# A change to a kernel

A Trainium2 kernel in raw Bass. Each change is traced through the code before it is run; then its result is given, and at the end why.

## The inputs

From the reference program:

~~~python
kernel_name = 'mk_early_fusion_d1_tok_img512_r4_4e34ba'
~~~

The reference program's inputs, by name, type and shape:

~~~text
x: float32 [8, 518, 518, 3]
txt: float32 [8, 77, 128]
L0_tok_conv_w: float32 [16, 16, 15, 128]
L0_tok_conv_b: float32 [128]
L0_tok_gamma: float32 [128]
L0_tok_beta: float32 [128]
L0_tok_dense_w: float32 [128, 128]
L0_tok_dense_b: float32 [128]
L0_attn_W_in: float32 [128, 1536]
L0_attn_b_in: float32 [1536]
L0_attn_W_out: float32 [512, 128]
L0_attn_b_out: float32 [128]
L0_ffn_pos_w: float32 [128, 1, 3]
L0_ffn_pos_b: float32 [128]
L0_ffn_qkv_w: float32 [384, 128]
L0_ffn_qkv_b: float32 [384]
L0_ffn_wo_w: float32 [128, 128]
L0_ffn_wo_b: float32 [128]
~~~

## The kernel

This version passes the check below. Parts that the changes do not touch are left out, as marked.

~~~python
from contextlib import ExitStack
import concourse.bass as bass
from concourse import mybir
B, IMG, CH = 8, 518, 3
P, D = 16, 128
G = (IMG - P) // P + 1
TXT = 77
L = G * G + TXT
NT = (L + 127) // 128
NPT = G * G // 128
LP = NT * 128
LAST = L - (NT - 1) * 128
U = P + 2
UV = U * CH
KU = 2 * UV
NK = U // 2
HA, DK = 8, 64
NP = HA // 2
HF, DF = 8, 16
TOK_EPS, EPS = 1e-3, 1e-5
NEG = -2.0 ** 127
FAR = -2.0 ** 100
MASK = -1.0e9
SHIFTS = [(1, 1), (1, 0), (1, 2), (0, 1), (2, 1)]
Q_PARTS = [0, 0, 1, 1, 0, 2, 1, 2]
K_PARTS = [0, 1, 0, 1, 2, 0, 2, 1]
class Heap:
    def __init__(self, items=()):
        self.items = sorted(items)
    def push(self, item):
        a, lo, hi = self.items, 0, len(self.items)
        while lo < hi:
            mid = (lo + hi) // 2
            if a[mid] < item:
                lo = mid + 1
            else:
                hi = mid
        a.insert(lo, item)
    def pop(self):
        return self.items.pop(0)
    def __bool__(self):
        return bool(self.items)
    def first(self):
        return self.items[0]
HALF = 512
MAIN = 2 * HALF
TAIL = L - MAIN
TILES = HF * NT
BATCH = 4
BATCHES = TILES // BATCH
SLOTS = BATCH + 1
X_SLOTS = 2
STACKS = 3
QUARTER = TILES // 4
PB_SLOTS = 4
PT_SLOTS = 4
BANKS = 3
WG = [list(range(g, min(g + 4, NT))) for g in range(0, NT, 4)]
def pieces(i):
    width = min(128 * (i + 1), L)
    return [(a, min(a + HALF, width)) for a in range(0, width, HALF)]
def groups(i):
    return [[(k, hh) for k in range(i + 1)[2 * g:2 * g + 2] for hh in range(2)] for g in range((i + 2) // 2)]
def last_turn(i, j):
    return min(2 * j + 1, len(groups(i)) - 1)
def x_slot(c, i):
    return 0 if i == 0 else 1 + (c * (NPT - 1) + i - 1) % X_SLOTS
UNIT = [(c, p, i) for c in range(B) for p in range(NP) for i in range(NT)]
FILL = [(*u, j) for u in UNIT for j in range(len(pieces(u[2])))]
WIDE = [f for f in FILL if f[3] < 2]
TURNED = [(*u, g) for u in UNIT for g in range(len(groups(u[2])))]
UNIT_NO, FILL_NO, WIDE_NO, TURNED_NO = ({e: n for n, e in enumerate(x)} for x in (UNIT, FILL, WIDE, TURNED))
OTHER = [(c, i) for c in range(B) for i in range(1, NPT)]
STEP = 6.3
IMAGE = TILES * STEP
class Plan:
    def __init__(self):
        self.events, self.later, self.bank_of, self.use_of = {}, {}, {}, {}
    def add(self, engine, us, due, event, *behind, opens=None, closes=None, lag=0.12, long=False):
        assert event not in self.events, event
        self.events[event] = [engine, us, due, list(behind), opens, closes, lag, long]
    def arrange(self):
# ... lines 83 to 99 left out
        while done < len(events):
# ... lines 101 to 103 left out
            for g in order:
# ... lines 105 to 107 left out
                while ready[g]:
                    item = ready[g].pop()
                    e = item[2]
                    _g, us, due, _b, opens, closes, lag, long = events[e]
                    if opens is not None and opens not in owner:
                        able = [b for b in range(BANKS) if free[b] is not None and free[b] <= now + 1e-9]
                        if not able or (long and opened is not None):
                            passed.append(item)
                            continue
# ... lines 117 to 126 left out
                if chosen is None:
                    continue
                _g, us, due, _b, opens, closes, lag, long = events[chosen]
                order[g].append(chosen)
                busy[g] = now + us
                self.spent[g] += us
                self.end[chosen] = now + us
                done += 1
                if long and opens == opened and closes:
                    opened = None
                if closes is not None and opens is None:
                    free[owner[closes]] = now + us + lag
                    tick.push(now + us + lag)
                tick.push(now + us)
                for f in follow.get(chosen, ()):
                    left[f] -= 1
                    self.later[f] = max(self.later.get(f, 0.0), now + us + (lag if events[f][0] != g or lag > 1 else 0.06))
                    if left[f] == 0:
                        count += 1
                        soon.push((self.later[f], count, f))
            times = [t for t in busy.values() if t > now + 1e-9]
            if soon:
                times.append(soon.first()[0])
            while tick and tick.first() <= now + 1e-9:
                tick.pop()
            if tick:
                times.append(tick.first())
            times = [t for t in times if t > now + 1e-9]
            assert times or done == len(events)
# ... lines 156 to 158 left out
def make_plan():
    plan = Plan()
    add = plan.add
    def group(event, us, due, evac, evac_us, *behind, evac_engine="ACT", evac_behind=()):
        add("PE", us, due, event, *behind, *evac_behind, opens=event)
        add(evac_engine, evac_us, due + 1.0, evac, event, *evac_behind, closes=event)
    for c in range(B):
        s0 = c * IMAGE
        c0 = s0 - IMAGE
        t0 = c0 - 30 * STEP
        for i in range(NPT):
            due = t0 + i * 3.0 * STEP
            if i == 0:
                prior = [("turn_x", c - 1, 0, 2)] if c else []
            else:
                n = OTHER.index((c, i)) - X_SLOTS
                prior = [("turn_x", *OTHER[n], 2)] if n >= 0 else []
            add("SP", 0.9, due - 60, ("load_x", c, i), *prior, lag=5.0)
            for j, ks in enumerate(WG):
                group(("turn_x", c, i, j), 0.16 * len(ks), due, ("copy_x", c, i, j), 0.15 + 0.11 * len(ks),
                      ("load_x", c, i), *([("turn_x", c, i, j - 1)] if j else []), evac_behind=[("conv", c, i - 1, j)] if i else [("conv", c - 1, NPT - 1, j)] if c else [])
            for j, ks in enumerate(WG):
                add("PE", 0.31 * len(ks), due + 2, ("conv", c, i, j), ("copy_x", c, i, j),
                    *([("conv", c, i, j - 1)] if j else [("turn_z", c - 1, i // 4)] if c else []), opens=("conv", c, i), closes=(j == 2), long=True)
            add("ACT", 0.27, due + 3, ("copy_y", c, i), ("conv", c, i, 2),
                *([("turn_z", c - 1, i // 4)] if c else []), closes=("conv", c, i))
            add("DVE", 0.45, due + 4, ("stat_t", c, i), ("copy_y", c, i))
        due = t0 + 25 * STEP
        add("DVE", 0.2, due, ("var_t", c), *[("stat_t", c, i) for i in range(NPT)])
        add("ACT", 0.45, due, ("ln_t", c), ("var_t", c))
        add("DVE", 1.0, due, ("newton_t", c), ("ln_t", c), *([("normal_t", c - 1, NPT - 1)] if c else []))
        for i in range(NPT):
            add("POOL", 0.38, due + 1, ("normal_t", c, i), ("newton_t", c))
        for g in range(2):
# ... lines 193 to 196 left out
            add("POOL", 1.25, due + 4, ("bias_h", c, g), ("copy_h", c, g))
        add("SP", 0.1, due, ("load_txt", c), *([("add_res", c - 1, 2)] if c else []), lag=3.0)
        for i in range(NT):
            add("DVE", 0.45, due + 5, ("stat_1", c, i), ("bias_h", c, i // 4) if i < NPT else ("load_txt", c))
# ... lines 201 to 203 left out
        for i in range(NT):
            add("POOL", 0.38, due + 6, ("normal_1", c, i), ("newton_1", c), *[("dense", c, g) for g in range(2)],
                *([("turn_2", c - 1, i // 4)] if c else []))
        for g, ts in enumerate(WG):
            group(("turn_1", c, g), 0.16 * len(ts), due + 7, ("copy_1", c, g), 0.15 + 0.11 * len(ts),
                  *[("normal_1", c, i) for i in ts],
# ... lines 210 to 214 left out
        def fill_due(n):
            return c0 + 1 * STEP + n * pace
        last_fill = [f for f in fills if f[1] == NP - 1][-1]
        for p in range(NP):
            mine = [n for n, f in enumerate(fills) if f[1] == p]
            due = fill_due(mine[0]) - 8
            before_p = (c, p - 1) if p else (c - 1, NP - 1)
            two_back = divmod(c * NP + p - 2, NP)
            add("SP", 0.3, due - 40, ("load_w", c, p), *([("proj", *two_back, s, g) for s in range(3) for g in range(3)]
                                                       if two_back[0] >= 0 else []), lag=3.0)
            for s in range(3):
                for g in range(3):
                    prior = []
                    if before_p[0] >= 0:
                        if s < 2:
                            prior = [("scores", *[f for f in FILL if f[:2] == before_p][-1])]
                        else:
                            prior = [("sum_causal", *[t for t in TURNED if t[:2] == before_p][-1])]
                        if p == 0 and s < 2:
                            prior += [("split3", c - 1, s)]
                    group(("proj", c, p, s, g), 1.15 if g < 2 else 0.3, due + (10 if s == 2 else g * 1.0),
                          ("keep_p", c, p, s, g), 0.65 if g < 2 else 0.37, ("copy_1", c, g), ("load_w", c, p), evac_behind=prior)
            for n in mine:
                f = fills[n]
# ... lines 239 to 262 left out
                if diagonal:
                    J = j
# ... lines 265 to 286 left out
        due = c0 + 58 * STEP
# ... lines 288 to 329 left out
            def tile(back):
                return ((n - back) // TILES, (n - back) % TILES)
# ... lines 332 to 340 left out
                *([("add", *tile(2))] if n >= 2 else []))
# ... lines 342 to 367 left out
        due = s0 + IMAGE + 3 * STEP
# ... lines 369 to 378 left out
PLAN = make_plan()
ORDER = PLAN.arrange()
NTH = {}
# ... lines 382 to 386 left out
def nth(*event):
    return NTH[event]
def image_tile(c, t, back):
    return (c * TILES + t - back) // TILES, (c * TILES + t - back) % TILES
def build(nc, x, txt, conv_w, conv_b, gamma, beta, dense_w, dense_b, W_in, b_in, W_out, b_out,
          pos_w, pos_b, qkv_w, qkv_b, wo_w, wo_b, out):
    f32, bf16 = mybir.dt.float32, mybir.dt.bfloat16
    ALU = mybir.AluOpType
    ACT = mybir.ActivationFunctionType
    AX = mybir.AxisListType
    ctx = ExitStack()
    with ctx:
        def sb(name, shape, dt=f32):
            return ctx.enter_context(nc.sbuf_tensor(name, shape, dt))
        def sem(name):
            return ctx.enter_context(nc.semaphore(name))
        ident = sb("ident", [128, 128])
        ident_b = sb("ident_b", [128, 128], bf16)
        mask_b = sb("mask_b", [128, 128], bf16)
        Wf = sb("Wf", [128, NK, D])
        gW = sb("gW", [D, D])
        dbB = sb("dbB", [128, D])
# ... lines 409 to 415 left out
        WT = sb("WT", [D, 4, D])
        X = sb("X", [128, 1 + X_SLOTS, U * UV])
        XT = sb("XT", [128, NK * 128])
        Wp = sb("Wp", [D, 2, 3, 2 * DK])
        HN = sb("HN", [128, NPT, D])
        H = sb("H", [128, NT, D])
# ... lines 422 to 424 left out
        PB = sb("PB", [128, PB_SLOTS, 2, HALF])
        PBt = sb("PBt", [128, 2, TAIL])
        PTc = sb("PTc", [128, PT_SLOTS, HALF])
        OT = sb("OT", [128, NP, LP])
# ... lines 429 to 432 left out
        A = sb("A", [128, 3, L])
        E1 = sb("E1", [128, 2, L])
        PT = sb("PT", [128, SLOTS, LP])
        VF_W = NT * HF * (DF + 1)
# ... lines 437 to 443 left out
        guess = sb("guess", [128, 3, NT])
        newton = sb("newton", [128, 3, NT])
        rstd = sb("rstd", [128, 3, NT])
        shift = sb("shift", [128, 3, NT])
        negmax = sb("negmax", [128, 2, 3, 2])
        newmax = sb("newmax", [128, 2])
        gaps = sb("gaps", [128, 2, 2, 2])
        fix = sb("fix", [128, 2, 2, 2])
        rowsum = sb("rowsum", [128, 2, 3, 2])
        sums = sb("sums", [128, 2, 2, 2])
        rinv = sb("rinv", [128, 2, 2])
        top = sb("top", [128, 3, 16])
        negtop = sb("negtop", [128, 3])
        stage = stack[:, :, :, :, :].rearrange("p n a h t -> p (n a h t)").bitcast(f32)
        fold = stage[:, 0:5 * NK * D].rearrange("p (s t d) -> p s t d", s=5, t=NK)
        rawT = stage[:, 0:4 * D].rearrange("p (s d) -> p s d", s=4)
        dW = A[:, 0, 0:D]
        columns = E1[:, :, :].rearrange("p a t -> p (a t)")[:, 0:6 * 128].rearrange("p (s n) -> p s n", s=6)
        Vp = qk[:, 2, :].rearrange("p (t d) -> p t d", t=NT)
        parts = OT[:, :, :].rearrange("p a t -> p (a t)")[:, 0:3 * LP].bitcast(bf16).rearrange(
            "p (a s t) -> p a s t", a=2, s=3)
        qkf = qk[:, 0:2, :]
        zT = X1[:, :, :].rearrange("p t d -> p (t d)")
        Oc = x2T[:, :].rearrange("p (t d) -> p t d", t=NT)
        OcT = xpT
        LN = {"t": 0, "1": 1, "2": 2}
        def Vf_of(rows, k, h):
            o = (k * HF + h) * (DF + 1)
            return Vf[0:rows, o:o + 32]
        def chunk(c, p, i, j):
            if j == 2:
                return PBt[:, :, :]
            a, z = pieces(i)[j]
            return PB[:, WIDE_NO[c, p, i, j] % PB_SLOTS, :, 0:z - a]
        def span(g):
            return slice(HALF * g, min(HALF * g + HALF, LP))
        logit_ps = ctx.enter_context(nc.psum_tensor("logit_ps", [128, 3 * HALF], f32))
        score_ps = ctx.enter_context(nc.psum_tensor("score_ps", [128, 2 * HALF], f32))
        bank_ps = [ctx.enter_context(nc.psum_tensor(f"bank_ps{b}", [128, HALF], f32)) for b in range(BANKS)]
        score_v = score_ps[:, :].rearrange("p (h n) -> p h n", h=2)
        scratch = nc.dram_tensor("qk_parts", (2, 2, 3, D, LP), bf16, kind="Internal").ap()
        w_loaded = sem("w_loaded")
        fold_loaded = sem("fold_loaded")
        zeroed = sem("zeroed")
        cleared = sem("cleared")
        consts = sem("consts")
        setup_v = sem("setup_v")
        setup_g = sem("setup_g")
        setup_pe = sem("setup_pe")
        setup_done = sem("setup_done")
        x_loaded = [sem(f"x_loaded{i}") for i in range(1 + X_SLOTS)]
        txt_loaded = sem("txt_loaded")
        wp_loaded = [sem("wp_loaded0"), sem("wp_loaded1")]
# ... lines 497 to 537 left out
        def bank(group):
            return bank_ps[PLAN.bank_of[group]]
        def claim(group):
            b, use = PLAN.bank_of[group], PLAN.use_of[group]
            if use > 0:
                nc.tensor.wait_ge(bank_free[b], use)
            return bank_ps[b]
        def done(group):
            return bank_done[PLAN.bank_of[group]]
        def free(group):
            return bank_free[PLAN.bank_of[group]]
        def filled(eng, group):
            eng.wait_ge(bank_done[PLAN.bank_of[group]], PLAN.use_of[group] + 1)
            return bank_ps[PLAN.bank_of[group]]
        def copied(eng, *of):
            for b in range(BANKS):
                uses = [PLAN.use_of[group] + 1 for group in of if PLAN.bank_of[group] == b]
                if uses:
                    eng.wait_ge(bank_free[b], max(uses))
        conv_v = conv_w.rearrange("h w c d -> w c h d")
        FIRST_LOADS, ALL_LOADS = 16, 18
        ctx.enter_context(nc.allow_non_contiguous_dma(reason="columns of biases, once"))
        block = ctx.enter_context(nc.Block())
        @block.sync
        def _(sp):
            def load(dst, src):
                sp.dma_start(dst, src).then_inc(w_loaded, 16)
            load(dW, dense_w)
            load(cols[:, 0:1], gamma.rearrange("(p o) -> p o", o=1))
            load(cols[:, 1:2], beta.rearrange("(p o) -> p o", o=1))
            load(cols[:, 2:5], pos_w.rearrange("p o k -> p (o k)"))
            load(cols[:, 5:6], pos_b.rearrange("(p o) -> p o", o=1))
            load(fqkv[:, :], qkv_b.rearrange("(s p) -> p s", p=D))
            for dst, src in ((dbB, dense_b), (boutB, b_out), (woB, wo_b)):
                load(dst[:, :], src.rearrange("(o n) -> o n", o=1).broadcast_to((128, D)))
            for hh in range(2):
                for s in range(3):
                    load(bqkv[DK * hh:DK * hh + DK, :, s],
                         b_in.rearrange("(p h s d) -> h s d p", p=NP, h=2, s=3)[hh, s])
            load(Wo1[:, :, :], W_out.rearrange("(t p) n -> p t n", p=128))
            sp.wait_ge(zeroed, 2)
            for s, (du, dv) in enumerate(SHIFTS):
                for par in range(2):
                    ph0 = (par - du) % 2
                    t0 = (ph0 + du) // 2
                    for c in range(CH):
                        first = par * UV + dv * CH + c
                        sp.dma_start(fold[first:first + CH * (P - 1) + 1:CH, s, t0:t0 + P // 2, :],
                                     conv_v[:, CH * s + c, ph0::2, :]).then_inc(fold_loaded, 16)
            sp.dma_start(Wf[KU:KU + 1, 0, :], conv_b.rearrange("(o n) -> o n", o=1)).then_inc(fold_loaded, 16)
            x_flat = x.rearrange("b h w c -> b (h w c)")
            win_v = W_in.rearrange("c (p h s d) -> p s c h d", p=NP, h=2, s=3)
            def patches(b, row, rows, j0, j1, e0):
                start = x_flat[b].offset + (row * IMG * CH + j0 * P * CH - CH + e0)
                return bass.AP(x.tensor, start, [[P * CH, j1 - j0], [IMG * CH, rows], [1, UV - e0]])
            sp.wait_ge(cleared, 6)
            first_raw = True
            for e in ORDER["SP"]:
                event, c, *of = e
                if event == "load_x":
                    i, = of
                    s = x_slot(c, i)
                    if i == 0 and c > 0:
                        filled(sp, ("turn_x", c - 1, 0, 2))
                    elif i > 0 and OTHER.index((c, i)) >= X_SLOTS:
                        filled(sp, ("turn_x", *OTHER[OTHER.index((c, i)) - X_SLOTS], 2))
                    for r in range(4):
                        row = P * (4 * i + r) - 1
                        u0 = 1 if row < 0 else 0
                        dst = X[32 * r:32 * r + 32, s, :].rearrange("p (u e) -> p u e", u=U)
                        sp.dma_start(dst[1:G, u0:U, :], patches(c, row + u0, U - u0, 1, G, 0)
                                     ).then_inc(x_loaded[s], 16)
                        sp.dma_start(dst[0:1, u0:U, CH:UV], patches(c, row + u0, U - u0, 0, 1, CH)
                                     ).then_inc(x_loaded[s], 16)
                elif event == "load_txt":
                    if c > 0:
                        copied(sp, ("res", c - 1, 2))
                    sp.dma_start(H[0:TXT, NT - 1, :], txt[c]).then_inc(txt_loaded, 16)
                elif event == "load_w":
                    p, = of
                    n = c * NP + p
                    if n >= 2:
                        c2, p2 = divmod(n - 2, NP)
                        for s in range(3):
                            for g in range(3):
                                filled(sp, ("proj", c2, p2, s, g))
                    for s in range(3):
                        sp.dma_start(Wp[:, n % 2, s, :].rearrange("c (h d) -> c h d", h=2), win_v[p, s]
                                     ).then_inc(wp_loaded[n % 2], 16)
                elif event == "save":
                    sp.wait_ge(split_done, nth("split3", c, 0))
                    sp.wait_ge(split_done, nth("split3", c, 1))
                    if c >= 2:
                        n = 4 * (c - 2) + 3
                        sp.wait_ge(stacked[n % STACKS], 256 * (n // STACKS + 1))
                    for a in range(2):
                        sp.dma_start(scratch[c % 2, a].rearrange("s d t -> d s t"), parts[:, a]).then_inc(saved, 16)
                elif event == "stack":
                    quarter, = of
                    n = 4 * c + quarter
                    hs = slice(HF // 4 * quarter, HF // 4 * quarter + HF // 4)
                    sp.wait_ge(saved, 32 * (c + 1))
                    if n >= STACKS:
                        c0, q0 = divmod(n - STACKS, 4)
                        sp.wait_ge(logit_done, nth("logits", c0, QUARTER * (q0 + 1) - 1))
                    else:
                        sp.wait_ge(setup_pe, 2)
                    for a, which in enumerate((Q_PARTS, K_PARTS)):
                        for r, s in enumerate(which):
                            sp.dma_start(stack[DF * r:DF * r + DF, n % STACKS, a, :, :],
                                         scratch[c % 2, a, s].rearrange("(h d) t -> d h t", h=HF)[:, hs, :]
                                         ).then_inc(stacked[n % STACKS], 16)
                elif event == "store":
                    copied(sp, *[("outp", c, g) for g in range(3)])
                    sp.dma_start(out[c, 0:NPT * 128, :].rearrange("(t p) d -> p t d", p=128),
                                 H1[:, c % 2, 0:NPT, :]).then_inc(stored[c % 2], 16)
                    sp.dma_start(out[c, NPT * 128:L, :], H1[0:LAST, c % 2, NT - 1, :]).then_inc(stored[c % 2], 16)
                if first_raw and event == "load_w" and (c, *of) == (0, 0):
                    first_raw = False
                    sp.wait_ge(setup_g, 4)
                    load(rawT[:, 0:3, :], qkv_w.rearrange("(s p) n -> p s n", p=128))
                    load(rawT[:, 3, :], wo_w)
            for half in range(2):
                sp.wait_ge(stored[half], B // 2 * 32)
        @block.gpsimd
        def _(pool):
            nc.gpsimd.memset(stage[:, 0:5 * NK * D], 0.0).then_inc(zeroed, 1)
            nc.gpsimd.memset(Wf[:, 0, :], 0.0).then_inc(zeroed, 1)
            pool.wait_ge(zeroed, 2)
            nc.gpsimd.memset(ident[:, :], 0.0).then_inc(cleared, 1)
            nc.gpsimd.memset(mask_b[:, :], 0.0).then_inc(cleared, 1)
            nc.gpsimd.memset(X[:, :, :], 0.0).then_inc(cleared, 1)
            nc.gpsimd.memset(H[:, NT - 1, :], 0.0).then_inc(cleared, 1)
            nc.gpsimd.memset(xpT[:, :], 0.0).then_inc(cleared, 1)
            nc.gpsimd.memset(Vf[:, :], 1.0).then_inc(cleared, 1)
            nc.gpsimd.memset(XT[:, 0:128], 1.0).then_inc(cleared, 1)
            pool.wait_ge(cleared, 7)
# ... lines 675 to 679 left out
            nc.gpsimd.tensor_copy(ident_b[:, :], ident[:, :]).then_inc(consts, 1)
            pool.wait_ge(fold_loaded, 16 * 31)
            nc.gpsimd.tensor_tensor(Wf[0:KU], fold[0:KU, 0], fold[0:KU, 1], ALU.add).then_inc(setup_g, 1)
            for s in range(2, 5):
                pool.wait_ge(setup_g, s - 1)
                nc.gpsimd.tensor_tensor(Wf[0:KU], Wf[0:KU], fold[0:KU, s], ALU.add).then_inc(setup_g, 1)
            pool.wait_ge(setup_g, 4)
            pool.wait_ge(setup_done, 4)
            small = [0]
            def settle(ins):
                ins.then_inc(total_g, 1)
                small[0] += 1
                pool.wait_ge(total_g, small[0])
            def rows_of(tile_row):
                return tile_row.unsqueeze(1)
            for e in ORDER["POOL"]:
                event, c, *of = e
                if event in ("normal_t", "normal_1", "normal_2"):
                    i, = of
                    k = LN[event[-1]]
                    pool.wait_ge(rstd_known[k], nth("newton_" + event[-1], c))
                    if event == "normal_1" and i == 0:
                        for g in range(2):
                            filled(pool, ("dense", c, g))
                    src = HN[:, i, :] if k == 0 else H[:, i, :] if k == 1 else H1[:, c % 2, i, :]
                    dst = HN[:, i, :] if k == 0 else X1[:, i, :]
                    nc.gpsimd.tensor_scalar(dst, src, rstd[:, k, i:i + 1], shift[:, k, i:i + 1], ALU.mult, ALU.add
                                            ).then_inc(normal[k], 1)
                elif event == "bias_h":
# ... lines 709 to 793 left out
        def _(pe):
            def chunks(start, width):
                cuts = [start] + [x for x in range(HALF, 3 * HALF, HALF) if start < x < start + width] + [start + width]
                return list(zip(cuts, cuts[1:]))
            def turn(where, srcs):
                for j, src in enumerate(srcs):
                    w = src.shape[-1]
                    last = nc.tensor.transpose(where[0:w, 128 * j:128 * j + 128], src, ident[:, :])
                return last
            pe.wait_ge(consts, 3)
            pe.wait_ge(setup_v, 3)
            nc.tensor.matmul(score_ps[:, 0:D], columns[:, 0, :], dW, start=True, stop=True)
            for q in range(NP):
                last = nc.tensor.matmul(score_ps[:, HALF:HALF + D], columns[:, 1 + q, :], Wo1[:, q, :],
                                        start=(q == 0), stop=(q == NP - 1))
            last.then_inc(setup_pe, 1)
            pe.wait_ge(w_loaded, 16 * ALL_LOADS)
            for s in range(4):
                last = nc.tensor.transpose(logit_ps[:, D * s:D * s + D], rawT[:, s, :], ident[:, :])
            last.then_inc(setup_pe, 1)
            pe.wait_ge(setup_done, 3)
            nc.tensor.matmul(bank_ps[0][:, 0:D], columns[:, 5, :], WT[:, 3, :], start=True, stop=True
                             ).then_inc(setup_pe, 1)
            pe.wait_ge(setup_done, 4)
            pe.wait_ge(setup_g, 4)
            pe.wait_ge(cleared, 7)
            for e in ORDER["PE"]:
                event, c, *of = e
                if event == "turn_x":
                    i, j = of
                    where = claim(e)
                    s = x_slot(c, i)
                    if j == 0:
                        loads = c + 1 if i == 0 else OTHER.index((c, i)) // X_SLOTS + 1
                        pe.wait_ge(x_loaded[s], 128 * loads)
                    turn(where, [X[:, s, KU * k:KU * k + KU] for k in WG[j]]).then_inc(done(e), 1)
                elif event == "conv":
                    i, j = of
                    group = ("conv", c, i)
                    where = claim(group) if j == 0 else bank(group)
                    copied(pe, ("turn_x", c, i, j))
                    for k in WG[j]:
                        rows = KU + 1 if k == 0 else KU
                        last = nc.tensor.matmul(where[:, 0:D], XT[0:rows, 128 * k:128 * k + 128], Wf[0:rows, k, :],
                                                start=(k == 0), stop=(k == NK - 1))
                    if j == len(WG) - 1:
                        last.then_inc(done(group), 1)
                elif event == "turn_z":
                    g, = of
                    where = claim(e)
                    pe.wait_ge(normal[0], max(nth("normal_t", c, i) for i in WG[g]))
                    turn(where, [HN[:, i, :] for i in WG[g]]).then_inc(done(e), 1)
                elif event == "dense":
                    g, = of
                    where = claim(e)
                    copied(pe, ("turn_z", c, g))
                    for q, i in enumerate(WG[g]):
                        last = nc.tensor.matmul(where[:, 128 * q:128 * q + 128], zT[:, 128 * i:128 * i + 128], gW[:, :],
                                                start=True, stop=True)
                    last.then_inc(done(e), 1)
                elif event in ("turn_1", "turn_2"):
# ... lines 855 to 859 left out
                elif event == "proj":
# ... lines 861 to 866 left out
                    if s < 2:
                        cs = span(g)
                        last = nc.tensor.matmul(where[:, 0:cs.stop - cs.start], w, xT[:, cs], start=True, stop=True)
                    else:
                        for q, i in enumerate(WG[g]):
                            last = nc.tensor.matmul(where[:, 128 * q:128 * q + 128], xT[:, 128 * i:128 * i + 128], w,
                                                    start=True, stop=True)
                    last.then_inc(done(e), 1)
                elif event == "scores":
                    p, i, j = of
                    if i % 4 == 0 and j == 0:
                        copied(pe, ("proj", c, p, 0, i // 4))
                    if i % 4 == 0 and j == i // 4:
                        copied(pe, ("proj", c, p, 1, j))
                    if FILL_NO[(c, *of)] > 0:
# ... lines 882 to 884 left out
                    for hh in range(2):
                        rows = slice(DK * hh, DK * hh + DK)
                        last = nc.tensor.matmul(score_v[:, hh, 0:z - a], qk[rows, 0, 128 * i:128 * i + 128],
                                                qk[rows, 1, a:z], start=True, stop=not diagonal)
                    if diagonal:
                        d = 128 * i - a
                        for hh in range(2):
                            last = nc.tensor.matmul(score_v[:, hh, d:z - a], ident_b[:, :], mask_b[:, 0:z - a - d],
                                                    start=False, stop=True)
                    last.then_inc(score_done, 1)
                elif event == "turn_causal":
# ... lines 896 to 900 left out
                elif event == "sum_causal":
# ... lines 902 to 904 left out
                    copied(pe, ("turn_causal", c, p, i, g))
                    if i % 4 == 0 and g == i // 2:
                        copied(pe, ("proj", c, p, 2, i // 4))
                    if c > 0 and (p, i, g) == (0, 0, 0):
# ... lines 909 to 929 left out
                elif event == "fqk":
# ... lines 931 to 933 left out
                    cs = span(g)
                    nc.tensor.matmul(where[:, 0:cs.stop - cs.start], WT[:, s, :], xpT[:, cs], start=True, stop=True
                                     ).then_inc(done(e), 1)
                elif event == "fv":
                    g, = of
                    where = claim(e)
                    pe.wait_ge(pos_done, c + 1)
                    for q, i in enumerate(WG[g]):
                        last = nc.tensor.matmul(where[:, 128 * q:128 * q + 128], xpT[:, 128 * i:128 * i + 128],
                                                WT[:, 2, :], start=True, stop=True)
                    last.then_inc(done(e), 1)
                elif event == "logits":
# ... lines 946 to 953 left out
                    for c0, c1 in chunks(0, L):
                        last = nc.tensor.matmul(logit_ps[:, c0:c1], stack[:, quarter % STACKS, 0, h % 2, 128 * i:128 * i + 128],
                                                stack[:, quarter % STACKS, 1, h % 2, c0:c1], start=True, stop=True)
                    last.then_inc(logit_done, 1)
                elif event == "turn_sparse":
# ... lines 959 to 986 left out
                elif event == "turn_o":
                    g, = of
                    where = claim(e)
                    pe.wait_ge(mixed, c + 1)
                    turn(where, [Oc[:, t, :] for t in WG[g]]).then_inc(done(e), 1)
                elif event == "outp":
                    g, = of
                    where = claim(e)
                    copied(pe, ("turn_o", c, g))
                    for q, t in enumerate(WG[g]):
                        last = nc.tensor.matmul(where[:, 128 * q:128 * q + 128], OcT[:, 128 * t:128 * t + 128],
                                                WT[:, 3, :], start=True, stop=True)
                    last.then_inc(done(e), 1)
        @block.scalar
        def _(act):
            nc.scalar.preload_act_table_set("natural_log_exp_and_others")
            for e in ORDER["ACT"]:
                event, c, *of = e
                if event == "copy_x":
                    i, j = of
                    group = ("turn_x", c, i, j)
                    where = filled(act, group)
                    w = 128 * len(WG[j])
                    nc.scalar.copy(XT[0:KU, HALF * j:HALF * j + w], where[0:KU, 0:w]).then_inc(free(group), 1)
                elif event == "copy_y":
                    i, = of
                    group = ("conv", c, i)
                    where = filled(act, group)
                    nc.scalar.copy(HN[:, i, :], where[:, 0:D]).then_inc(free(group), 1)
                elif event in ("ln_t", "ln_1", "ln_2"):
                    k = LN[event[-1]]
# ... lines 1018 to 1023 left out
                elif event == "copy_z":
                    g, = of
                    group = ("turn_z", c, g)
                    where = filled(act, group)
                    if c > 0 and g == 0:
                        act.wait_ge(resid_x, c)
                    nc.scalar.copy(zT[:, span(g)], where[:, :]).then_inc(free(group), 1)
# ... lines 1031 to 1038 left out
                elif event in ("copy_1", "copy_2"):
# ... lines 1040 to 1042 left out
                    cs = span(g)
                    dst = xT if event == "copy_1" else x2T
                    nc.scalar.copy(dst[:, cs], where[:, 0:cs.stop - cs.start]).then_inc(free(group), 1)
                elif event == "keep_p":
                    p, s, g = of
                    group = ("proj", c, p, s, g)
                    where = filled(act, group)
                    cs = span(g)
                    if c > 0 and p == 0 and s < 2 and g == 0:
                        act.wait_ge(split_done, nth("split3", c - 1, s))
                    if s < 2:
# ... lines 1054 to 1058 left out
                elif event == "exp_part":
                    p, i, j = of
                    u = UNIT_NO[c, p, i]
                    act.wait_ge(rowmax, nth("rowmax", c, p, i, j))
                    if j == 0 and u >= 2:
                        act.wait_ge(inverted, nth("invert", *UNIT[u - 2]))
                    if j < 2 and WIDE_NO[(c, *of)] >= PB_SLOTS:
                        oc, op, oi, oj = WIDE[WIDE_NO[(c, *of)] - PB_SLOTS]
                        filled(act, ("turn_causal", oc, op, oi, last_turn(oi, oj)))
                    elif j == 2 and u >= NT:
                        filled(act, ("turn_causal", *UNIT[u - NT], 4))
                    w = chunk(c, p, i, j)
# ... lines 1071 to 1139 left out
                elif event == "keep_o":
                    b, = of
                    group = ("back", c, b)
                    where = filled(act, group)
                    if c > 0 and b == 0:
                        act.wait_ge(mixed, c)
                    nc.scalar.copy(Os[:, BATCH * b:BATCH * b + BATCH, :],
                                   where[:, 0:128].rearrange("p (g e) -> p g e", g=BATCH)[:, :, 0:DF + 1]
                                   ).then_inc(free(group), 1)
                elif event == "copy_o":
                    g, = of
                    group = ("turn_o", c, g)
                    where = filled(act, group)
                    cs = span(g)
                    nc.scalar.copy(OcT[:, cs], where[:, 0:cs.stop - cs.start]).then_inc(free(group), 1)
        @block.vector
        def _(dve):
            dve.wait_ge(w_loaded, 16 * FIRST_LOADS)
            nc.vector.tensor_copy(columns[:, 0, :], cols[:, 1:2].broadcast_to((D, 128))).then_inc(setup_v, 1)
            for q in range(NP):
                last = nc.vector.tensor_copy(columns[:, 1 + q, :], bqkv[:, q, 2:3].broadcast_to((128, 128)))
            last.then_inc(setup_v, 1)
            nc.vector.tensor_copy(columns[:, 5, :], fqkv[:, 2:3].broadcast_to((128, 128))).then_inc(setup_v, 1)
            nc.vector.tensor_scalar(gW[:, :], dW, cols[:, 0:1], None, ALU.mult).then_inc(setup_v, 1)
            nc.vector.tensor_scalar(bqkv[:, :, 0], bqkv[:, :, 0], DK ** -0.5, None, ALU.mult).then_inc(setup_v, 1)
            nc.vector.tensor_scalar(fqkv[:, 0:1], fqkv[:, 0:1], D ** -0.5, None, ALU.mult).then_inc(setup_v, 1)
            nc.vector.tensor_scalar(posw1[:, :], cols[:, 3:4], 1.0, None, ALU.add).then_inc(setup_v, 1)
            dve.wait_ge(setup_v, 7)
            dve.wait_ge(setup_pe, 1)
            nc.vector.tensor_tensor(dbB[:, :], score_ps[:, 0:D], dbB[:, :], ALU.add).then_inc(setup_done, 1)
            nc.vector.tensor_tensor(boutB[:, :], score_ps[:, HALF:HALF + D], boutB[:, :], ALU.add
                                    ).then_inc(setup_done, 1)
            dve.wait_ge(setup_pe, 2)
# ... lines 1173 to 1177 left out
            def settle(ins):
                ins.then_inc(ln_v, 1)
                small["ln"] += 1
                dve.wait_ge(ln_v, small["ln"])
            for e in ORDER["DVE"]:
# ... lines 1183 to 1220 left out
                elif event == "rowmax":
# ... lines 1222 to 1225 left out
                    if j == 0:
                        nc.vector.reduce_max(negmax[:, s, 0, :], score_v[:, :, 0:z - a], AX.X, negate=True
                                             ).then_inc(rowmax, 1)
                    else:
                        nc.vector.reduce_max(newmax[:, :], score_v[:, :, 0:z - a], AX.X, negate=True
                                             ).then_inc(max_v, 1)
                        small["max"] += 1
# ... lines 1233 to 1294 left out
                elif event == "add_out":
# ... lines 1296 to 1300 left out
                    rows = H1[:, c % 2, t0:t1, :].rearrange("p t d -> p (t d)")
                    nc.vector.tensor_tensor(rows, where[:, 0:128 * (t1 - t0)], rows, ALU.add).then_inc(free(group), 1)
_INS = ["x", "txt", "L0_tok_conv_w", "L0_tok_conv_b", "L0_tok_gamma", "L0_tok_beta", "L0_tok_dense_w",
        "L0_tok_dense_b", "L0_attn_W_in", "L0_attn_b_in", "L0_attn_W_out", "L0_attn_b_out", "L0_ffn_pos_w",
        "L0_ffn_pos_b", "L0_ffn_qkv_w", "L0_ffn_qkv_b", "L0_ffn_wo_w", "L0_ffn_wo_b"]
def kernel(**inputs):
# ... lines 1307 to 1311 left out
    for name in _INS:
        a = np.ascontiguousarray(inputs[name])
        arrays[f"in_{name}"] = a
        args.append(nc.dram_tensor(f"in_{name}", a.shape, mybir.dt.from_np(a.dtype), kind="ExternalInput").ap())
    args.append(nc.dram_tensor("out_0", (B, L, D), mybir.dt.float32, kind="ExternalOutput").ap())
# ... lines 1317 to 1320 left out
~~~

## The check

Each version is built for the chip and then run in the instruction-level simulator with its race detector on. The run must end, and the outputs must be finite and agree with the reference within bounds. A version can fail by a data race, a semaphore race, a deadlock, NaN or inf, wrong values, a read of memory that it has not written, or a refusal by the build. The simulator fills memory that was never written with NaN and refuses most reads of bytes that still belong to an earlier tile. The race detector takes semaphore waits and drains, with what follows from them, as order. Queue order serves between TensorE's matmuls and transposes, except in the row-tile case below; on another engine it does not order a compute instruction's write after an earlier compute instruction's read, whatever the distance. It also counts as data races, when nothing orders them, two engines on one PSUM bank and 32-partition quadrant, reads included; two matmuls from different row tiles of one tiling mode into one bank and quadrant; and two Pool instructions in which different Q7 cores both read or both write the same 16 partitions, the cores being counted from each operand's start partition. A wait on an engine's compute instruction covers its earlier compute instructions. Most reads of SBUF or PSUM bytes last written under another tensor's name are refused, padding included.

## Change 1, to the kernel above

~~~diff
--- before.py
+++ after.py
@@ -173,7 +173,7 @@
             else:
                 n = OTHER.index((c, i)) - X_SLOTS
                 prior = [("turn_x", *OTHER[n], 2)] if n >= 0 else []
-            add("SP", 0.9, due - 60, ("load_x", c, i), *prior, lag=5.0)
+            add("SP", 6.0, due - 60, ("load_x", c, i), *prior, lag=4.0)
             for j, ks in enumerate(WG):
                 group(("turn_x", c, i, j), 0.16 * len(ks), due, ("copy_x", c, i, j), 0.15 + 0.11 * len(ks),
                       ("load_x", c, i), *([("turn_x", c, i, j - 1)] if j else []), evac_behind=[("conv", c, i - 1, j)] if i else [("conv", c - 1, NPT - 1, j)] if c else [])
@@ -456,7 +456,7 @@
         negtop = sb("negtop", [128, 3])
         stage = stack[:, :, :, :, :].rearrange("p n a h t -> p (n a h t)").bitcast(f32)
         fold = stage[:, 0:5 * NK * D].rearrange("p (s t d) -> p s t d", s=5, t=NK)
-        rawT = stage[:, 0:4 * D].rearrange("p (s d) -> p s d", s=4)
+        rawT = PB[:, 0, :, :].rearrange("p h n -> p (h n)")[:, 0:4 * D].rearrange("p (s d) -> p s d", s=4)
         dW = A[:, 0, 0:D]
         columns = E1[:, :, :].rearrange("p a t -> p (a t)")[:, 0:6 * 128].rearrange("p (s n) -> p s n", s=6)
         Vp = qk[:, 2, :].rearrange("p (t d) -> p t d", t=NT)
@@ -575,23 +575,14 @@
                     load(bqkv[DK * hh:DK * hh + DK, :, s],
                          b_in.rearrange("(p h s d) -> h s d p", p=NP, h=2, s=3)[hh, s])
             load(Wo1[:, :, :], W_out.rearrange("(t p) n -> p t n", p=128))
-            sp.wait_ge(zeroed, 2)
-            for s, (du, dv) in enumerate(SHIFTS):
-                for par in range(2):
-                    ph0 = (par - du) % 2
-                    t0 = (ph0 + du) // 2
-                    for c in range(CH):
-                        first = par * UV + dv * CH + c
-                        sp.dma_start(fold[first:first + CH * (P - 1) + 1:CH, s, t0:t0 + P // 2, :],
-                                     conv_v[:, CH * s + c, ph0::2, :]).then_inc(fold_loaded, 16)
-            sp.dma_start(Wf[KU:KU + 1, 0, :], conv_b.rearrange("(o n) -> o n", o=1)).then_inc(fold_loaded, 16)
+            load(rawT[:, 0:3, :], qkv_w.rearrange("(s p) n -> p s n", p=128))
+            load(rawT[:, 3, :], wo_w)
             x_flat = x.rearrange("b h w c -> b (h w c)")
             win_v = W_in.rearrange("c (p h s d) -> p s c h d", p=NP, h=2, s=3)
             def patches(b, row, rows, j0, j1, e0):
                 start = x_flat[b].offset + (row * IMG * CH + j0 * P * CH - CH + e0)
                 return bass.AP(x.tensor, start, [[P * CH, j1 - j0], [IMG * CH, rows], [1, UV - e0]])
             sp.wait_ge(cleared, 6)
-            first_raw = True
             for e in ORDER["SP"]:
                 event, c, *of = e
                 if event == "load_x":
@@ -605,7 +596,9 @@
                         row = P * (4 * i + r) - 1
                         u0 = 1 if row < 0 else 0
                         dst = X[32 * r:32 * r + 32, s, :].rearrange("p (u e) -> p u e", u=U)
-                        sp.dma_start(dst[1:G, u0:U, :], patches(c, row + u0, U - u0, 1, G, 0)
+                        sp.dma_start(dst[1:17, u0:U, :], patches(c, row + u0, U - u0, 1, 17, 0)
+                                     ).then_inc(x_loaded[s], 16)
+                        sp.dma_start(dst[17:G, u0:U, :], patches(c, row + u0, U - u0, 17, G, 0)
                                      ).then_inc(x_loaded[s], 16)
                         sp.dma_start(dst[0:1, u0:U, CH:UV], patches(c, row + u0, U - u0, 0, 1, CH)
                                      ).then_inc(x_loaded[s], 16)
@@ -652,11 +645,6 @@
                     sp.dma_start(out[c, 0:NPT * 128, :].rearrange("(t p) d -> p t d", p=128),
                                  H1[:, c % 2, 0:NPT, :]).then_inc(stored[c % 2], 16)
                     sp.dma_start(out[c, NPT * 128:L, :], H1[0:LAST, c % 2, NT - 1, :]).then_inc(stored[c % 2], 16)
-                if first_raw and event == "load_w" and (c, *of) == (0, 0):
-                    first_raw = False
-                    sp.wait_ge(setup_g, 4)
-                    load(rawT[:, 0:3, :], qkv_w.rearrange("(s p) n -> p s n", p=128))
-                    load(rawT[:, 3, :], wo_w)
             for half in range(2):
                 sp.wait_ge(stored[half], B // 2 * 32)
         @block.gpsimd
@@ -815,7 +803,6 @@
             nc.tensor.matmul(bank_ps[0][:, 0:D], columns[:, 5, :], WT[:, 3, :], start=True, stop=True
                              ).then_inc(setup_pe, 1)
             pe.wait_ge(setup_done, 4)
-            pe.wait_ge(setup_g, 4)
             pe.wait_ge(cleared, 7)
             for e in ORDER["PE"]:
                 event, c, *of = e
@@ -825,12 +812,14 @@
                     s = x_slot(c, i)
                     if j == 0:
                         loads = c + 1 if i == 0 else OTHER.index((c, i)) // X_SLOTS + 1
-                        pe.wait_ge(x_loaded[s], 128 * loads)
+                        pe.wait_ge(x_loaded[s], 192 * loads)
                     turn(where, [X[:, s, KU * k:KU * k + KU] for k in WG[j]]).then_inc(done(e), 1)
                 elif event == "conv":
                     i, j = of
                     group = ("conv", c, i)
                     where = claim(group) if j == 0 else bank(group)
+                    if (c, i, j) == (0, 0, 0):
+                        pe.wait_ge(setup_g, 4)
                     copied(pe, ("turn_x", c, i, j))
                     for k in WG[j]:
                         rows = KU + 1 if k == 0 else KU
@@ -999,6 +988,16 @@
                     last.then_inc(done(e), 1)
         @block.scalar
         def _(act):
+            act.wait_ge(zeroed, 2)
+            for s, (du, dv) in enumerate(SHIFTS):
+                for par in range(2):
+                    ph0 = (par - du) % 2
+                    t0 = (ph0 + du) // 2
+                    for c in range(CH):
+                        first = par * UV + dv * CH + c
+                        act.dma_start(fold[first:first + CH * (P - 1) + 1:CH, s, t0:t0 + P // 2, :],
+                                      conv_v[:, CH * s + c, ph0::2, :]).then_inc(fold_loaded, 16)
+            act.dma_start(Wf[KU:KU + 1, 0, :], conv_b.rearrange("(o n) -> o n", o=1)).then_inc(fold_loaded, 16)
             nc.scalar.preload_act_table_set("natural_log_exp_and_others")
             for e in ORDER["ACT"]:
                 event, c, *of = e
~~~

### Trace

1. The hunks in order.
 - Plan: `load_x` costs 6.0 us with lag 4.0; this can reorder the engine lists.
 - `rawT` moves from `stage` (tensor stack) to PB slot 0.
 - SP loses its `zeroed` wait and the 31 fold/bias DMAs; the two `rawT` loads are issued at once on `w_loaded`.
 - `load_x` issues three DMAs per r instead of two.
 - The late raw load and its `setup_g` wait are removed.
 - PE's `setup_g` wait moves from before the loop to `conv` (0,0,0).
 - The `x_loaded` threshold goes from 128 to 192 per load.
 - ACT issues the 31 DMAs after `zeroed` >= 2.

2. Plan. G = 32, NPT = 8, so B = 8 gives 64 loads of 6.0 us, 384 us of SP time. IMAGE is 72 * 6.3 = 453.6 us, so SP keeps up. The dependencies passed to `add` are unchanged: slot 0 waits for `("turn_x", c - 1, 0, 2)`, and the others for the turn two back in OTHER. Does a new order break the counts? `nth`, `bank_of` and `use_of` are taken from the plan itself, so they move with it. `arrange` is partly left out; nothing printed shows a dependency that rested only on the old durations.

3. `rawT` shape. PB is [128, 4, 2, 512] f32. Slot 0 flattens to 1024 columns, of which 512 are taken as [128, 4, 128], 2 KiB per partition. No bitcast is needed and nothing grows. The loads write `rawT[:, 0:3, :]` and `rawT[:, 3, :]` under the name PB, and PE transposes read the same name after `w_loaded` >= 288. All four s are written.

4. Can `exp_part` overwrite slot 0 while PE still transposes `rawT`? Its first use waits for `rowmax`, which follows a `scores` matmul on PE, which comes after the four transposes on the same queue. The Trainium skill (TensorE) says matmuls start and complete in program order; a transpose is a matmul with transpose mode. So this write is ordered after the reads.

5. The `w_loaded` counts. First part: dense_w, gamma, beta, pos_w, pos_b are 5, qkv_b 6, three broadcasts 9, six bqkv 15, Wo1 16. That matches FIRST_LOADS = 16, and with the two raw loads ALL_LOADS = 18. PE's 288 needs everything.
 DVE waits `w_loaded, 16 * FIRST_LOADS` = 256. Loads 17 and 18 now follow on the SP queue with no wait between. Can their increments meet 256 early? The Trainium skill (DMA) warns that completion is not FIFO per issuing engine and that two DMAs sharing a semaphore can fill a count, so on silicon the answer can be yes.
 Before the change, load 17 stood behind `setup_g` >= 4, hence behind `fold_loaded` >= 496. That wait names the fold DMAs, not the first 16 loads. No printed path led from DVE's wait at 256 to load 17, nor did a direct wait of SP on `w_loaded`. The order of 17 after 16 therefore already rested on the SP queue, if the omitted Pool lines add nothing. If the check counts earlier DMAs of one queue as covered by later ones, both versions are ordered. If it counted no such order, the old version had the same ambiguous wait. A looser case remains: fold completion covering the first 16 loads while 17 alone is not held behind 16. This stays open as the main risk, a semaphore race.

6. Removed `zeroed` wait on SP. What SP still writes early is PB and the constants, none in `stage` or `Wf`. The moved block on ACT opens with `act.wait_ge(zeroed, 2)`, covering both memsets. Its count is 5 * 2 * 3 = 30 plus the bias, 31; Pool waits 16 * 31. SP no longer increments `fold_loaded`, so the total agrees.

7. ACT legality. DMAs issued from ACT are HWDGE, and these are plain f32 copies. Destination rows: first = par * 54 + dv * 3 + c, largest 54 + 6 + 2 = 62, then 16 partitions step 3 up to 107, below KU = 108. The bias goes to row 108 of `Wf`, which the Pool adds (rows 0 to 107) do not touch.

8. `load_x` sums. Per tile 4 * 3 * 16 = 192. dst[1:17] takes 16 partitions from patches 1 to 17; dst[17:32] takes 15 from 17 to 32; dst[0:1] is unchanged. For j = 31 the columns run 1485 to 1539 within 1554; the bottom row is 16 * 31 - 1 + 17 = 512 below 518. The thresholds are 192, 384, and so on; slot reuse waits for the last turn, so no later load of a slot is in flight when a threshold is tested. Nothing wrong here.

9. PE's moved wait. Is `conv` (0,0,0) the first reader of `Wf`? `turn_x` (0, 1, j) is planned behind conv (0, 0, j), and conv j behind j - 1, so later convs follow. Turns before it need only `ident`, X and the banks; `consts`, `cleared` 7 and `setup_done` 4 are still waited for at the head. `XT` row 108 of ones comes under `cleared` 7.

10. Deadlock? PE at conv waits for Pool's adds; these need the ACT DMAs, which need only `zeroed`. Pool reaches `setup_done` 4 after its adds, and DVE and PE deliver that in setup, from loads that now wait for nothing. The chain has no cycle.

11. The `stack` event. For n < 3 it waits `setup_pe` >= 2, which formerly implied the fold reads were over, since the raw loads stood behind `setup_g` 4. Now it does not. Can a stack DMA overwrite `fold` while Pool reads it? It also waits `saved` >= 32, and `save` waits for `split3`, which stems from image 0 through `fqk`, projection and conv. The first conv waits `setup_g` >= 4, so PE's chain carries the order.

12. Other setup buffers: `dW` in A and `columns` in E1 are read by PE before the loop and rewritten only by later image work. `logit_ps` is read by DVE after `setup_pe` 2 as before.

13. Weighing. Counts, aliases and the moved waits close. The riskiest new access is the `rawT` write in PB slot 0, closed by PE order before `rowmax`; the lost fold guard closes through `saved`. What remains is the 256 wait with 18 loads in flight. Since the old version showed no explicit order there either, the forecast is a pass, with a semaphore race as the first alternative.

Verdict before the run: it passes the check (chance of passing: 62 in 100).

### Result

The version failed with a semaphore race.

~~~text
SemaphoreRace: DVE (I-52914) waits for semaphore $100 w_loaded >= 256, which can be met by SP (I-52) (incremented it to 16), SP (I-53) (incremented it to 32), SP (I-54) (incremented it to 48), SP (I-55) (incremented it to 64), SP (I-56) (incremented it to 80), SP (I-57) (incremented it to 96), SP (I-58) (incremented it to 112), SP (I-59) (incremented it to 128), SP (I-60) (incremented it to 144), SP (I-61) (incremented it to 160), SP (I-62) (incremented it to 176), SP (I-63) (incremented it to 192), SP (I-64) (incremented it to 208), SP (I-65) (incremented it to 224), SP (I-66) (incremented it to 240), SP (I-67) (incremented it to 256) and also by SP (I-54) (incremented it to 48), SP (I-55) (incremented it to 64), SP (I-56) (incremented it to 80), SP (I-57) (incremented it to 96), SP (I-58) (incremented it to 112), SP (I-59) (incremented it to 128), SP (I-60) (incremented it to 144), SP 
~~~

## Trying a fix

Step 5 found this race: DVE I-52914 waits for `w_loaded` >= 256, while the hoisted `rawT` loads allow 288. The alternative list starts at I-54 and is cut off. `FIRST_LOADS` must count all 18 loads; changing the constant also covers any left-out wait that uses it.

~~~diff
--- before.py
+++ after.py
@@ -556,5 +556,5 @@
                     eng.wait_ge(bank_free[b], max(uses))
         conv_v = conv_w.rearrange("h w c d -> w c h d")
-        FIRST_LOADS, ALL_LOADS = 16, 18
+        FIRST_LOADS, ALL_LOADS = 18, 18
         ctx.enter_context(nc.allow_non_contiguous_dma(reason="columns of biases, once"))
         block = ctx.enter_context(nc.Block())
~~~

Exactly 18 loads increment `w_loaded`, so 288 needs every one and no other increment can stand in. All 18 are issued before SP waits for `cleared`, so DVE's larger wait cannot form a cycle with setup. PE already waits for 288. The remaining risk is a fault hidden by this early message, such as an order lost through the new plan or in left-out lines; the printed guards on `fold` and PB slot 0 hold, so a pass is likely. Chance of passing: 84 in 100.

The patched version passed the check.

The run confirms that waiting for all 18 loads removes the race; the patched version was not run on a chip. It cures the fault; it gives up only that DVE's setup, with what waits for it, could start before the raw loads land. "`FIRST_LOADS` must count all 18 loads" is too strong: a semaphore of their own for the `rawT` loads would also do. Whether a left-out line uses the constant cannot be seen here.

## Why change 1 failed

For a wait for at least a count of DMA increments, those that it did not count are safe only if ordered after the wait or after the increments it counted. The message names a breach of this, and the Trainium skill's DMA page gives the hazard: two DMAs in flight on one semaphore can fill a count for each other.

Before the change, `sp.wait_ge(setup_g, 4)`, behind Pool's full `fold_loaded` count, held the raw loads back and likely gave that order.

On a chip, DVE could read `cols`, `bqkv` or `dW` before they landed.

The trace in hindsight. Step 5 saw the fault and argued it away: "If it counted no such order, the old version had the same ambiguous wait." That assumed queue order was all the old version had. Yet the same step recites its other protection, `setup_g` >= 4 behind `fold_loaded` >= 496, a full-count wait on DMAs issued after the 16 loads. Each DMA engine's semaphore write lands after that engine's earlier writes, and the fold DMAs span 16 partitions, so each runs on all 16 engines. Removing that chain was a real loss. The step's other branch, "both versions are ordered", fails for the changed version: a later DMA can stand for the earlier ones only where something waits on it, and change 1 left no wait between load 16 and load 17.

Step 13's "the old version showed no explicit order there either" repeats the error; passing code was used to excuse a path the change deleted. The patched version does not restore that path; it makes the count total, so none is needed.

Step 2 also compares 384 us of loads for all eight images with one image's 453.6 us; per image it is 48 us, so its conclusion holds.

To carry over. When a change moves DMAs that share a semaphore ahead of the wait that held them back, recount every wait on that semaphore: a threshold below the total now in flight can be met by the wrong DMAs, even on one queue, unless the increments it does not count are ordered after the wait or after those it counts.
